# Exchange phase: query columns folded into the per-tile table gather, with the angle and log scratch buffers merged into existing storage

A Trainium2 kernel in raw Bass, reviewed for correctness before it was run.

## The reference

~~~python
import numpy as np
import jax
import jax.numpy as jnp
def _softmax(x, axis=-1):
    return jax.nn.softmax(x, axis=axis)
def _gelu(x):
    return jax.nn.gelu(x, approximate=True)
def _silu(x):
    return jax.nn.silu(x)
def _sigmoid(x):
    return jax.nn.sigmoid(x)
def _layernorm(x, axis=-1, eps=1e-05):
    m = jnp.mean(x, axis=axis, keepdims=True)
    v = jnp.var(x, axis=axis, keepdims=True)
    return (x - m) / jnp.sqrt(v + eps)
def _scatter_add(tgt, idx, src, axis=0):
    return tgt.at[idx].add(src)
def _segment_sum(src, seg, n):
    return jax.ops.segment_sum(src, seg, n)
kernel_name = 'mk_gnn_resnorm_d1_gnn_r8_62e729'
def setup_inputs(seed: int=0):
    np.random.seed(seed)
    _w = jnp.asarray
    def _rec_inputs():
        import jax
        import jax.numpy as jnp
        _gk = jax.random.key(seed)
        x = 7.22e-05 + 1 * jax.random.normal(jax.random.fold_in(_gk, 1), (6250, 256), jnp.float32)
        src = jax.random.randint(jax.random.fold_in(_gk, 2), (200000,), 0, 6250, jnp.int32)
        dst = jnp.minimum((6250 * jax.random.uniform(jax.random.fold_in(_gk, 3), (200000,)) ** 2.0).astype(jnp.int32), 49999)
        _o = jnp.argsort(dst, stable=True)
        src = src[_o]
        dst = dst[_o]
        edge_attr_5 = jax.random.uniform(jax.random.fold_in(_gk, 11), (200000, 5), jnp.float32, 0.0, 99.9996)
        node_type_19 = jax.random.randint(jax.random.fold_in(_gk, 13), (6250,), 0, 19, jnp.int32)
        return (x, src, dst, edge_attr_5, node_type_19)
    x, src, dst, edge_attr_5, node_type_19 = _rec_inputs()
    def _L0_gnn_setup():
        import jax, jax.numpy as jnp
        import numpy as np
        N = 4096
        E = 16384
        IN = 256
        OUT = 256
        TD = 32
        H = 4
        T = 19
        PROJ = OUT - 2 * TD
        DK = (OUT - TD) // H
        SQRT_DK = float(np.sqrt(DK))
        LN_EPS = 1e-05
        def time_emb(t, w, b):
            return jnp.cos(jnp.log(t + 1.0)[:, None] * w[None, :] + b[None, :])
        def typed_linear(x, W, b, node_type):
            out = jnp.zeros((x.shape[0], W.shape[2]), x.dtype)
            for t in range(W.shape[0]):
                out = jnp.where((node_type == t)[:, None], x @ W[t] + b[t], out)
            return out
        def seg_softmax(att, idx, n):
            m = jax.ops.segment_max(att, idx, num_segments=n)
            e = jnp.exp(att - m[idx])
            s = jax.ops.segment_sum(e, idx, num_segments=n)
            return e / (s[idx] + 1e-16)
        key = jax.random.key(seed)
        ks = jax.random.split(key, 8)
        x = jax.random.normal(ks[0], (N, IN), jnp.float32)
        node_type = jax.random.randint(ks[1], (N,), 0, T, jnp.int32)
        edge_index = jax.random.randint(ks[2], (2, E), 0, N, jnp.int32)
        times = jax.random.uniform(ks[3], (E, 3), jnp.float32, 0.0, 100.0)
        edge_attr = jnp.concatenate([times, node_type[edge_index[0]][:, None].astype(jnp.float32), node_type[edge_index[1]][:, None].astype(jnp.float32)], axis=1)
        s = 0.02
        Wk = jax.random.normal(ks[4], (T, IN, PROJ), jnp.float32) * s
        Wq = jax.random.normal(ks[5], (T, IN, PROJ), jnp.float32) * s
        Wv = jax.random.normal(ks[6], (T, IN, PROJ), jnp.float32) * s
        bk = jnp.zeros((T, PROJ), jnp.float32)
        bq = jnp.zeros((T, PROJ), jnp.float32)
        bv = jnp.zeros((T, PROJ), jnp.float32)
        Wa = jax.random.normal(ks[7], (T, 2 * OUT, IN), jnp.float32) * s
        ba = jnp.zeros((T, IN), jnp.float32)
        gamma = jnp.ones((T, IN), jnp.float32)
        beta = jnp.zeros((T, IN), jnp.float32)
        w_time = jnp.asarray(1.0 / 10 ** np.linspace(0, 1.5, TD), jnp.float32)
        b_time = jnp.zeros((TD,), jnp.float32)
        return dict(x=x, node_type=node_type, edge_index=edge_index, edge_attr=edge_attr, Wk=Wk, bk=bk, Wq=Wq, bq=bq, Wv=Wv, bv=bv, Wa=Wa, ba=ba, gamma=gamma, beta=beta, w_time=w_time, b_time=b_time)
    _L0_gnn_all = _L0_gnn_setup()
    _L0_gnn_in = {k: v for k, v in _L0_gnn_all.items() if k in ('Wk', 'bk', 'Wq', 'bq', 'Wv', 'bv', 'Wa', 'ba', 'gamma', 'beta', 'w_time', 'b_time')}
    del _L0_gnn_all
    return {'x': x, 'src': src, 'dst': dst, 'edge_attr_5': edge_attr_5, 'node_type_19': node_type_19, 'L0_gnn_Wk': _L0_gnn_in['Wk'], 'L0_gnn_bk': _L0_gnn_in['bk'], 'L0_gnn_Wq': _L0_gnn_in['Wq'], 'L0_gnn_bq': _L0_gnn_in['bq'], 'L0_gnn_Wv': _L0_gnn_in['Wv'], 'L0_gnn_bv': _L0_gnn_in['bv'], 'L0_gnn_Wa': _L0_gnn_in['Wa'], 'L0_gnn_ba': _L0_gnn_in['ba'], 'L0_gnn_gamma': _L0_gnn_in['gamma'], 'L0_gnn_beta': _L0_gnn_in['beta'], 'L0_gnn_w_time': _L0_gnn_in['w_time'], 'L0_gnn_b_time': _L0_gnn_in['b_time']}
def reference(x, src, dst, edge_attr_5, node_type_19, L0_gnn_Wk, L0_gnn_bk, L0_gnn_Wq, L0_gnn_bq, L0_gnn_Wv, L0_gnn_bv, L0_gnn_Wa, L0_gnn_ba, L0_gnn_gamma, L0_gnn_beta, L0_gnn_w_time, L0_gnn_b_time):
    import jax
    import jax.numpy as jnp
    def _L0_gnn_ref(x, node_type, edge_index, edge_attr, Wk, bk, Wq, bq, Wv, bv, Wa, ba, gamma, beta, w_time, b_time):
        import jax, jax.numpy as jnp
        import numpy as np
        N = 4096
        E = 16384
        IN = 256
        OUT = 256
        TD = 32
        H = 4
        T = 19
        PROJ = OUT - 2 * TD
        DK = (OUT - TD) // H
        SQRT_DK = float(np.sqrt(DK))
        LN_EPS = 1e-05
        def time_emb(t, w, b):
            return jnp.cos(jnp.log(t + 1.0)[:, None] * w[None, :] + b[None, :])
        def typed_linear(x, W, b, node_type):
            out = jnp.zeros((x.shape[0], W.shape[2]), x.dtype)
            for t in range(W.shape[0]):
                out = jnp.where((node_type == t)[:, None], x @ W[t] + b[t], out)
            return out
        def seg_softmax(att, idx, n):
            m = jax.ops.segment_max(att, idx, num_segments=n)
            e = jnp.exp(att - m[idx])
            s = jax.ops.segment_sum(e, idx, num_segments=n)
            return e / (s[idx] + 1e-16)
        row, col = (edge_index[0], edge_index[1])
        n = x.shape[0]
        K = typed_linear(x, Wk, bk, node_type)
        Q = typed_linear(x, Wq, bq, node_type)
        V = typed_linear(x, Wv, bv, node_type)
        e0 = time_emb(edge_attr[:, 0], w_time, b_time)
        e1 = time_emb(edge_attr[:, 1], w_time, b_time)
        e2 = time_emb(edge_attr[:, 2], w_time, b_time)
        def edge_msgs(Kn, Qn, Vn, ek, eq):
            k = jnp.concatenate([Kn, ek], axis=1).reshape(-1, H, DK)
            q = jnp.concatenate([Qn, eq], axis=1).reshape(-1, H, DK)
            att = jnp.einsum('ehd,ed->eh', k, q.sum(axis=1)) / SQRT_DK
            v = jnp.concatenate([Vn, ek], axis=1).reshape(-1, H, DK)
            return (att, v)
        att, v = edge_msgs(K[row], Q[col], V[row], e1, e2)
        att_i, v_i = edge_msgs(K[col], Q[row], V[col], e2, e1)
        att = seg_softmax(att, col, n)
        att_i = seg_softmax(att_i, row, n)
        res = (v * att[:, :, None]).reshape(-1, H * DK)
        res = jnp.concatenate([res, e0], axis=1)
        res_i = (v_i * att_i[:, :, None]).reshape(-1, H * DK)
        res_i = jnp.concatenate([res_i, e0], axis=1)
        agg = jax.ops.segment_sum(res, col, num_segments=n) + jax.ops.segment_sum(res_i, row, num_segments=n)
        h = jnp.concatenate([agg, agg], axis=1)
        o = typed_linear(h, Wa, ba, node_type)
        y = o + x
        mu = y.mean(axis=-1, keepdims=True)
        var = y.var(axis=-1, keepdims=True)
        yn = (y - mu) / jnp.sqrt(var + LN_EPS)
        return yn * gamma[node_type] + beta[node_type]
    edge_index = jnp.stack([src, dst])
    x = _layernorm(x + _L0_gnn_ref(x, node_type_19, edge_index, edge_attr_5, L0_gnn_Wk, L0_gnn_bk, L0_gnn_Wq, L0_gnn_bq, L0_gnn_Wv, L0_gnn_bv, L0_gnn_Wa, L0_gnn_ba, L0_gnn_gamma, L0_gnn_beta, L0_gnn_w_time, L0_gnn_b_time), axis=-1)
    return x
_drawn_inputs = setup_inputs
def setup_inputs(seed=0):
    import zlib
    import numpy as np
    out = dict(_drawn_inputs(seed))
    spreads = {'L0_gnn_bk': (0.0, 0.8),
     'L0_gnn_bq': (0.0, 0.8),
     'L0_gnn_bv': (0.0, 0.8),
     'L0_gnn_ba': (0.0, 0.8),
     'L0_gnn_gamma': (1.0, 0.2),
     'L0_gnn_beta': (0.0, 0.1),
     'L0_gnn_b_time': (0.0, 0.1)}
    factors = {'L0_gnn_Wk': 8.0, 'L0_gnn_Wq': 8.0, 'L0_gnn_Wv': 8.0}
    for name, (base, spread) in spreads.items():
        noise = np.random.default_rng([zlib.crc32(name.encode()), seed]).standard_normal(out[name].shape)
        drawn = base * np.exp(spread * noise) if base else spread * noise
        out[name] = jnp.asarray(drawn.astype(out[name].dtype))
    for name, factor in factors.items():
        out[name] = (out[name] * factor).astype(out[name].dtype)
    return out
~~~

## The kernel before

This version passed the check below.

Parts that the change does not touch are left out, as marked.

~~~python
import math
from contextlib import ExitStack
import numpy as np
import concourse.bass as bass
from concourse import mybir
F32 = mybir.dt.float32
BF16 = mybir.dt.bfloat16
F16 = mybir.dt.float16
I32 = mybir.dt.int32
ALU = mybir.AluOpType
ACT = mybir.ActivationFunctionType
AX = mybir.AxisListType.X
P = 128
MAGIC = 12582912.0
LOW = -1.0e38
PAD_LO = 128.0
LN_EPS = 1e-05
class Sizes:
    def __init__(self, x, dst, Wk, Wa, w_time):
        self.N, self.IN = x.shape
        self.E = dst.shape[0]
        self.T, _, self.PROJ = Wk.shape
# ... lines 23 to 72 left out
class Scope:
# ... lines 74 to 76 left out
    def sb(self, name, shape, dt=F32):
        return self.ctx.enter_context(self.nc.sbuf_tensor(f"{self.tag}_{name}", shape, dt))
    def pb(self, name, shape=(P, 512), dt=F32):
        return self.ctx.enter_context(self.nc.psum_tensor(f"{self.tag}_{name}", list(shape), dt))
    def sem(self, name):
        self.held.append(self.nc.alloc_semaphore(f"{self.tag}_{name}"))
# ... lines 83 to 112 left out
def projection_weights(nc, k, S, w, Wk, bk, Wq, bq, Wv, bv):
    KO = S.KW + S.DK
    for c in range(S.KC):
        r = slice(c * P, (c + 1) * P)
        nc.scalar.dma_start(w.Wqr[:, c, :, :], Wq[:, r, :].rearrange("t p n -> p t n")).then_inc(w.s_w, 16)
        nc.scalar.dma_start(w.W[:, c, :, 0:S.PROJ], Wv[:, r, :].rearrange("t p n -> p t n")).then_inc(w.s_w, 16)
        nc.scalar.dma_start(w.W[:, c, :, KO:S.TW], Wk[:, r, :].rearrange("t p n -> p t n")).then_inc(w.s_w, 16)
    nc.scalar.dma_start(w.bias[:, :, 0:S.PROJ], bc(bv, 0, P)).then_inc(w.s_w, 16)
    nc.scalar.dma_start(w.bias[:, :, KO:S.TW], bc(bk, 0, P)).then_inc(w.s_w, 16)
    nc.scalar.dma_start(w.bqr[:], bc(bq, 0, P)).then_inc(w.s_w, 16)
def group_nodes(nc, k, S, ntype, slots, w, *params):
    T, NO, CN, NTT, N = S.T, S.NO, S.CN, S.NTT, S.N
    RN = N - CN * P
    per = 512 // NO
    parts = [(t, min(t + per, T)) for t in range(0, T, per)]
    with ExitStack() as ctx:
# ... lines 129 to 149 left out
        NIN = 16 * ((CN > 0) + (RN > 0))
# ... lines 151 to 241 left out
def project(nc, k, S, x, w, table, joint):
    H, DK, PROJ, T, KC, B, NBT, N, IN = S.H, S.DK, S.PROJ, S.T, S.KC, S.B, S.NBT, S.N, S.IN
    TAIL = PROJ - (H - 1) * DK
    WN, QO = S.TW, S.KW
    RB = 4
    RK = 3
    with ExitStack() as ctx:
# ... lines 249 to 267 left out
        def _(pool):
            last_node = nc.gpsimd.to_reg(N - 1)
            def gathers(n):
                if n >= RB:
                    pool.wait_ge(s_xT, 2 * (n - RB + 1))
# ... lines 273 to 320 left out
        def _(act):
            for n in range(NBT):
                for j in range(2):
                    act.wait_ge(s_xT, 2 * n + j + 1)
                    if n >= 2:
                        act.wait_ge(s_p, (n - 1) * B)
                    nc.scalar.activation(xT[n % 2][:, 2 * j:2 * j + 2, :], pT[n % 2][j][:], ACT.Copy).then_inc(s_xTc, 1)
        @block.vector
        def _(dve):
            link, _ = chain(dve, s_dve)
            dve.wait_ge(s_w, 16 * (3 * KC + 3))
            for to, of in ((W, Wqr), (bias, bqr)):
# ... lines 333 to 340 left out
                if to is W:
                    nc.vector.memset(W[:, :, :, PROJ:QO], 0.0).then_inc(s_wq, 1)
            link(nc.vector.memset(bias[:, :, PROJ:QO], 0.0))
            flat = bias[:].rearrange("p t n -> p (t n)")
            for n in range(NBT):
# ... lines 346 to 348 left out
                for j in range(B):
                    dve.wait_ge(s_p, n * B + j + 1)
                    nc.vector.tensor_tensor(kv[n % RK][:, j, :], pP[j][:, 0:WN], flat[:, bass.ds(types[j] * WN, WN)], ALU.add).then_inc(s_kv, 1)
def one_hots(nc, S, k, oh_lo, oh_hi, piece, ramp_hi, par, col):
    for d in range(2):
# ... lines 354 to 356 left out
def sort_edges(nc, k, S, src, dst, edge_attr, recs, otile1, bys):
    CT, SG, NO = S.CT, S.SG, S.NO
# ... lines 359 to 374 left out
def count_owners(nc, k, S, src, dst, edge_attr, recs, otile1, tails, own, piece, inval, ln, ramp_hi, oh_lo, oh_hi, tri, sel, block4, base):
    CT, CE, REST, SG, NO, NT = S.CT, S.CE, S.REST, S.SG, S.NO, S.NT
    NG = CT // SG
    LN = S.LN
    TC = -(-NT // 4)
    assert TC <= 512
    with ExitStack() as ctx:
# ... lines 382 to 491 left out
        def _(pe):
            pe.wait_ge(s_c, 3)
            nc.tensor.matmul(pH[0][:, 0:LN * NO], zero[:, 0:P], zero[:], start=True, stop=True)
            nc.tensor.matmul(pH[1][:, 0:LN * NO], zero[:, 0:P], zero[:], start=True, stop=True).then_inc(s_h, 1)
            with pe.Fori(0, NG // 2) as i:
                for par in range(2):
# ... lines 498 to 503 left out
            for d in range(2):
                pe.wait_ge(s_hc, d + 1)
                nc.tensor.matmul(pO[0][:, 0:NO], k.below[:], tot[:, d, :], start=True, stop=True)
                nc.tensor.matmul(pO[1][:, 0:NO], k.ones[:], tot[:, d, :], start=True, stop=True).then_inc(s_o, 1)
                pe.wait_ge(s_oc, d + 1)
                for n in range(4):
# ... lines 510 to 512 left out
def place_edges(nc, k, S, recs, bys, tails, own, piece, inval, ln, ramp_hi, oh_lo, oh_hi, tri, sel, block4, base):
    CT, SG, NO, NT, REC, LN = S.CT, S.SG, S.NO, S.NT, S.REC, S.LN
    NG = CT // SG
    U = 4
    LO = LN * NO
    with ExitStack() as ctx:
# ... lines 519 to 561 left out
        def _(act):
            def stage(g, par):
                nc.scalar.activation(own_g[:, par], own[:, :, bass.ds(g * SG, SG)], ACT.Copy)
                nc.scalar.activation(piece_g[:, par, 0:4 * SG].rearrange("p (d a t) -> p d a t", d=2, a=2), piece[:, :, :, bass.ds(g * SG, SG)], ACT.Copy).then_inc(s_stage, 1)
            def transposed(n, u):
                act.wait_ge(s_tps, n + 1)
                nc.scalar.activation(t_lo[:, u % 2], pT[:], ACT.Copy).then_inc(s_tlo, 1)
            def counters(d, n):
                act.wait_ge(s_cnt[d], n + 1)
                nc.scalar.activation(whole[:, d, :], pC[d][:, 0:LO], ACT.Copy, scale=1.0 / 512, bias=MAGIC).then_inc(s_whole, 1)
                act.wait_ge(s_whole, 2 * n + d + 1)
                nc.scalar.activation(cur[:, d, 0, :], whole[:, d, :], ACT.Copy, scale=128.0, bias=-128.0 * MAGIC).then_inc(s_cur[d], 1)
            act.wait_ge(s_addr, 1)
            stage(0, 0)
# ... lines 576 to 578 left out
            def body(g, par, i, more):
# ... lines 580 to 585 left out
                nc.scalar.activation(rec[:, par, :, S.LO], piece[:, 0, 0, bass.ds(g * SG, SG)], ACT.Copy)
                nc.scalar.activation(rec[:, par, :, S.SRC], own[:, 1, bass.ds(g * SG, SG)], ACT.Copy).then_inc(s_rec, 1)
                for u in range(U):
                    if u < U - 1:
# ... lines 590 to 595 left out
        def _(pe):
# ... lines 597 to 606 left out
            def spread(g, par, u):
                pe.wait_ge(s_rows, g + 1)
                for b in range(2):
                    pe.wait_ge(s_eq[b], U * g + u)
                    nc.tensor.matmul(pB[b][:], sel[:, u % 2 * 4 + u // 2 * 2 + b, :], rows[:, par],
                                     start=True, stop=True).then_inc(s_b[b], 1)
            def look_up(g, par, u):
                d, n = u % 2, U * g + u
# ... lines 615 to 627 left out
            for d in range(2):
                nc.tensor.matmul(pC[d][:, 0:LO], k.ident[:], base[:, d].rearrange("p l o -> p (l o)"), start=True, stop=True).then_inc(s_cnt[d], 1)
            owner_rows(0, 0)
            transposes(0, 0, 0)
# ... lines 632 to 647 left out
        def _(dve):
# ... lines 649 to 654 left out
            PER = 5
# ... lines 656 to 715 left out
def angle_table(nc, k, S, s, w_time, b_time, blk):
    G, TD, REC = S.G, S.TD, S.REC
# ... lines 718 to 723 left out
    def _(sp):
        sp.dma_start(wb[:, 0:TD], w_time.unsqueeze(0)).then_inc(s_w, 16)
        sp.dma_start(wb[:, TD:2 * TD], b_time.unsqueeze(0)).then_inc(s_w, 16)
        sp.wait_ge(s_blk, 1)
        for t in range(G):
            r = t * REC
            for word, col in ((0, 1), (1, 2), (2, 0)):
                sp.dma_start(blk[r + word:r + word + 1, t * F3 + col * TD:t * F3 + (col + 1) * TD], wb[:, 0:TD]).then_inc(s_w, 16)
            sp.dma_start(blk[r + S.ONE:r + S.ONE + 1, t * F3:(t + 1) * F3], bq[:]).then_inc(s_w, 16)
        sp.wait_ge(s_w, 32 + 64 * G)
    @block.vector
    def _(dve):
        link, _ = chain(dve, s_dve)
        link(nc.vector.memset(blk[:], 0.0))
        dve.wait_ge(s_w, 32)
        link(nc.vector.tensor_scalar(wb[:, 0:2 * TD], wb[:, 0:2 * TD], 1.0 / (2 * math.pi), None, ALU.mult))
        nc.vector.tensor_scalar(bq[:].rearrange("p (a b) -> p a b", a=3), bc(wb[:, TD:2 * TD], 1, 3), 0.25, None, ALU.add).then_inc(s_blk, 1)
def ring(j, size):
    return j % size
def turn_of(i, j, size, period):
    return (period // size) * i + j // size
def exchange(nc, k, S, w_time, b_time, table, recs, spill, mid, runs, bys):
    NT, G, DK, PROJ, TD, H, NO, N, RC, REC = S.NT, S.G, S.DK, S.PROJ, S.TD, S.H, S.NO, S.N, S.RC, S.REC
    NS = NT // G
    GW = 2 * PROJ + DK
    KE = PROJ + TD
    VK = 2 * PROJ
    QT = DK - TD
    F3 = 3 * TD
    HG = G // 2
    XT = HG * F3
    RW = TD + S.TW + TD
    RQ = TD + S.KW
    R = 3
    PER = 12
    TAIL = NS - NS // PER * PER
    NOW = S.NOW
    assert TAIL >= 4
    with ExitStack() as ctx:
        s = Scope(nc, ctx, "exch")
        blk = s.sb("blk", [G * REC, G * F3])
        with ExitStack() as ctx2:
            angle_table(nc, k, S, Scope(nc, ctx2, "blk"), w_time, b_time, blk)
        tab = s.sb("tab", [P, NO, GW])
        row = [s.sb(f"row{n}", [P, G, RW]) for n in range(R)]
        kc = [s.sb(f"kc{n}", [P, G, KE]) for n in range(2)]
        pb = [s.sb(f"pb{n}", [P, G, RC]) for n in range(R)]
        rec = [s.sb(f"rec{n}", [P, G, REC]) for n in range(4)]
        at = [s.sb(f"at{n}", [P, G, H + 1]) for n in range(2)]
        of = [s.sb(f"of{n}", [P, G], I32) for n in range(R)]
        lob = [s.sb(f"lob{n}", [P, G], BF16) for n in range(2)]
        oh = s.sb("oh", [P, P, G], BF16)
        ohT = [s.sb(f"ohT{n}", [P, G, P]) for n in range(2)]
        logT = s.sb("logT", [G * REC, P])
        turns = s.sb("turns", [P, 2, HG, F3])
        frac = s.sb("frac", [P, G, F3])
        pG = [s.pb(f"pG{n}") for n in range(3)]
        pQ = [s.pb(f"pQ{n}", [P, G, DK]) for n in range(2)]
        pO = s.pb("pO", [P, G, P], BF16)
        pX = s.pb("pX")
        pU = [pX[:, 0:XT].rearrange("p (t f) -> p t f", f=F3), s.pb("pU", [P, HG, F3])[:]]
        (s_tab, s_oh, s_ot, s_otc, s_gat, s_ev, s_own, s_att, s_dve, s_sco, s_clr, s_turn, s_lob, s_of, s_lt, s_ltc, s_sin, s_sinv, s_q) = [
            s.sem(n) for n in ("tab", "oh", "ot", "otc", "gat", "ev", "own", "att", "dve", "sco", "clr", "turn", "lob", "of",
                               "lt", "ltc", "sin", "sinv", "q")]
        s_u, s_tu, s_fr, s_as = [[s.sem(f"{n}{h}") for h in range(2)] for n in ("u", "tu", "fr", "as")]
        s_row, s_v, s_mid, s_fwd = [[s.sem(f"{n}{h}") for h in range(R)] for n in ("row", "v", "mid", "fwd")]
        s_rec = [s.sem(f"rec{h}") for h in range(4)]
        block = ctx.enter_context(nc.Block())
        recs_v = recs.rearrange("(p c) f -> p c f", p=P)
        NTAB = 16 * 3 * (1 + (NO > 1))
        def rounds(eng, step):
            with eng.Fori(0, NS // PER) as i:
                for j in range(PER):
                    step(PER * i + j, i, j, 4)
            for j in range(TAIL):
                step(NS - TAIL + j, NS // PER, j, TAIL - 1 - j)
        @block.sync
        def _(sp):
            def records(n, j):
                q = ring(j, 4)
                sp.dma_start(rec[q][:], recs_v[:, bass.ds(n * G, G), :]).then_inc(s_rec[q], 16)
            for n in range(4):
                records(n, n)
            for a, b, c in ((0, PROJ, 0), (S.KW + DK, S.TW, PROJ), (S.KW, S.KW + DK, VK)):
                if NO > 1:
                    sp.dma_start(tab[:, 0:NO - 1, c:c + b - a],
                                 table[0:(NO - 1) * P, a:b].rearrange("(o p) f -> p o f", p=P)).then_inc(s_tab, 16)
                sp.wait_ge(s_clr, 1)
                sp.dma_start(tab[0:S.LAST, NO - 1, c:c + b - a], table[(NO - 1) * P:N, a:b]).then_inc(s_tab, 16)
            def step(n, i, j, left):
                h, q = ring(j, 2), ring(j, R)
                if left >= 4:
                    sp.wait_ge(s_own, n + 1)
                    records(n + 4, j + 4)
                sp.wait_ge(s_sinv, n + 1)
                sp.dma_start(spill[:, bass.ds(n * G, G), :], row[q][:, :, 0:2 * TD + PROJ]).then_inc(s_v[q], 16)
                sp.wait_ge(s_att, n + 1)
                sp.dma_start(runs[:, bass.ds(n * G, G), :], at[h][:]).then_inc(s_as[h], 16)
                sp.wait_ge(s_sco, n + 1)
# ... lines 823 to 830 left out
        def _(pool):
            last_node = nc.gpsimd.to_reg(N - 1)
            last_slot = nc.gpsimd.to_reg(P * S.NT - 1)
            def gathers(n, i, j):
                q = ring(j, R)
                pool.wait_ge(s_of, n + 1)
                pool.wait_ge(s_v[q], 16 * turn_of(i, j, R, PER))
# ... lines 838 to 842 left out
            def scatters(n, q):
                pool.wait_ge(s_sco, n + 1)
                pool.sem_inc(s_turn, 1)
                for t in range(NOW):
                    forward(nc, S, pb[q], t, bys, last_slot).then_inc(s_fwd[q], 16)
            def step(n, i, j, left):
                if left >= 2:
                    pool.wait_ge(s_sco, n)
                    gathers(n + 2, i, j + 2)
                scatters(n, ring(j, R))
            gathers(0, 0, 0)
            gathers(1, 0, 1)
            rounds(pool, step)
            for q in range(R):
                pool.wait_ge(s_fwd[q], 16 * NOW * (-(-(NS - q) // R)))
        @block.scalar
        def _(act):
            def lows(n, i, j):
                q = ring(j, 4)
                act.wait_ge(s_rec[q], 16 * (turn_of(i, j, 4, PER) + 1))
                act.wait_ge(s_oh, n - 1 if not isinstance(n, int) else max(n - 1, 0))
                nc.scalar.activation(lob[ring(j, 2)][:], rec[q][:, :, S.LO], ACT.Copy).then_inc(s_lob, 1)
            def sources(n, i, j):
                q = ring(j, R)
                act.wait_ge(s_row[q], 16 * G * turn_of(i, j, R, PER))
                nc.scalar.activation(of[q][:], rec[ring(j, 4)][:, :, S.SRC], ACT.Copy).then_inc(s_of, 1)
            def owners(n, i, j):
                h, q, r = ring(j, 2), ring(j, 4), ring(j, R)
                act.wait_ge(s_mid[r], 16 * turn_of(i, j, R, PER))
                act.wait_ge(s_fwd[r], 16 * NOW * turn_of(i, j, R, PER))
                act.wait_ge(s_as[h], 16 * turn_of(i, j, 2, PER))
                nc.scalar.activation(pb[r][:, :, S.SLOTC].bitcast(I32), rec[q][:, :, S.SLOT].bitcast(I32), ACT.Copy)
                nc.scalar.activation(pb[r][:, :, S.SC + H:S.SC + H + 1], rec[q][:, :, S.SRC:S.SRC + 1], ACT.Copy)
                nc.scalar.activation(at[h][:, :, H:H + 1], rec[q][:, :, S.OWN:S.OWN + 1], ACT.Copy).then_inc(s_own, 1)
            def whole_turns(n):
                for u in range(2):
                    act.wait_ge(s_u[u], n + 1)
                    act.wait_ge(s_fr[u], n)
                    nc.scalar.activation(turns[:, u], pU[u], ACT.Copy, bias=MAGIC).then_inc(s_tu[u], 1)
            def gathered(n, j):
                h, q = ring(j, 2), ring(j, R)
                act.wait_ge(s_sco, n - 1 if not isinstance(n, int) else max(n - 1, 0))
                for t in range(G):
                    act.wait_ge(s_gat, n * G + t + 1)
                    nc.scalar.activation(pb[q][:, t, 0:PROJ], pG[t % 3][:, 0:PROJ], ACT.Copy)
                    nc.scalar.activation(kc[h][:, t, 0:PROJ], pG[t % 3][:, PROJ:VK], ACT.Copy).then_inc(s_ev, 1)
            def transposed(n, j):
                act.wait_ge(s_ot, n + 1)
                if not (isinstance(n, int) and n < 2):
                    act.wait_ge(s_q, n - 1)
                nc.scalar.activation(ohT[ring(j, 2)][:], pO[:], ACT.Copy).then_inc(s_otc, 1)
                act.wait_ge(s_lt, n + 1)
                nc.scalar.activation(logT[:], pX[0:G * REC, XT:XT + P], ACT.Copy).then_inc(s_ltc, 1)
            def cosines(n, i, j):
                h, q = ring(j, 2), ring(j, R)
                r = row[q]
                act.wait_ge(s_fr[1], n + 1)
                nc.scalar.activation(pb[q][:, :, PROJ:PROJ + 2 * TD], frac[:, :, 0:2 * TD], ACT.Sin, scale=-2 * math.pi)
                nc.scalar.activation(kc[h][:, :, PROJ:KE], frac[:, :, 0:TD], ACT.Sin, scale=-2 * math.pi)
                act.wait_ge(s_row[q], 16 * G * (turn_of(i, j, R, PER) + 1))
                nc.scalar.activation(r[:, :, RW - TD:RW], frac[:, :, 2 * TD:F3], ACT.Sin, scale=-2 * math.pi).then_inc(s_sin, 1)
                nc.scalar.activation(r[:, :, 0:TD], frac[:, :, TD:2 * TD], ACT.Sin, scale=-2 * math.pi)
                nc.scalar.activation(r[:, :, TD + PROJ:RQ], frac[:, :, 2 * TD:F3], ACT.Sin, scale=-2 * math.pi).then_inc(s_sinv, 1)
            def step(n, i, j, left):
                if left >= 1:
                    whole_turns(n + 1)
                    owners(n + 1, i, j + 1)
                    gathered(n + 1, j + 1)
                if left >= 3:
                    lows(n + 3, i, j + 3)
                    sources(n + 3, i, j + 3)
                if left >= 2:
                    transposed(n + 2, j + 2)
                if left >= 1:
                    cosines(n + 1, i, j + 1)
            for n in range(2):
                lows(n, 0, n)
                sources(n, 0, n)
            transposed(0, 0)
            lows(2, 0, 2)
            sources(2, 0, 2)
            whole_turns(0)
            owners(0, 0, 0)
            gathered(0, 0)
            transposed(1, 1)
            cosines(0, 0, 0)
            rounds(act, step)
        @block.tensor
        def _(pe):
            def transposes(n, i, j):
                q = ring(j, 4)
                pe.wait_ge(s_oh, n + 1)
                pe.wait_ge(s_otc, n)
                pe.wait_ge(s_rec[q], 16 * (turn_of(i, j, 4, PER) + 1))
                pe.wait_ge(s_fr[0], n)
                for t in range(G):
                    last = nc.tensor.transpose(pO[:, t, :], oh[:, :, t], k.ident_b[:])
                last.then_inc(s_ot, 1)
                nc.tensor.transpose(pX[0:G * REC, XT:XT + P], rec[q][:].rearrange("p t f -> p (t f)"), k.ident[:]).then_inc(s_lt, 1)
            def angles(n):
                pe.wait_ge(s_ltc, n + 1)
                for u in range(2):
                    pe.wait_ge(s_fr[u], n)
                    nc.tensor.matmul(pU[u].rearrange("p t f -> p (t f)"), logT[:], blk[:, u * XT:(u + 1) * XT],
                                     start=True, stop=True).then_inc(s_u[u], 1)
            def gathers(n, j):
                _, tiles = nc.values_load_multi_w_load_instructions(
                    k.otile[0][0:1, bass.ds(n * G, G)], engines=[nc.tensor.engine], min_val=0, max_val=NO - 1,
                    skip_runtime_bounds_check_because="an owner's tile")
                flat = tab[:].rearrange("p o f -> p (o f)")
                pe.wait_ge(s_otc, n + 1)
                for t in range(G):
                    if t < 3:
                        pe.wait_ge(s_ev, n * G)
                    else:
                        pe.wait_ge(s_ev, n * G + t - 2)
                    nc.tensor.matmul(pG[t % 3][:, 0:VK], ohT[ring(j, 2)][:, t, :], flat[:, bass.ds(tiles[t] * GW, VK)],
                                     start=True, stop=True).then_inc(s_gat, 1)
                return tiles
            def queries(n, j, tiles):
                flat = tab[:].rearrange("p o f -> p (o f)")
                pe.wait_ge(s_att, n)
                for t in range(G):
                    last = nc.tensor.matmul(pQ[0][:, t, :], ohT[ring(j, 2)][:, t, :], flat[:, bass.ds(tiles[t] * GW + VK, DK)],
                                            start=True, stop=True)
                last.then_inc(s_q, 1)
            def step(n, i, j, left):
                if left >= 1:
                    angles(n + 1)
                    tiles = gathers(n + 1, j + 1)
                if left >= 2:
                    transposes(n + 2, i, j + 2)
                if left >= 1:
                    queries(n + 1, j + 1, tiles)
            transposes(0, 0, 0)
            pe.wait_ge(s_tab, NTAB)
            angles(0)
            tiles = gathers(0, 0)
            transposes(1, 0, 1)
            queries(0, 0, tiles)
            rounds(pe, step)
        @block.vector
        def _(dve):
            nc.vector.memset(tab[:, NO - 1, :], 0.0).then_inc(s_clr, 1)
            for q in range(R):
                nc.vector.memset(pb[q][:, :, S.RCW:RC], 0.0)
            def own_one_hots(n, j):
                h = ring(j, 2)
                dve.wait_ge(s_lob, n + 1)
                dve.wait_ge(s_ot, n)
                nc.vector.tensor_tensor(oh[:], bc(lob[h][:], 1, P), k.ramp16[:, :, 0:G], ALU.is_equal).then_inc(s_oh, 1)
            def parts_of_turns(n):
                dve.wait_ge(s_sinv, n)
                for u in range(2):
                    dve.wait_ge(s_tu[u], n + 1)
                    nc.vector.scalar_tensor_tensor(out=frac[:, u * HG:(u + 1) * HG, :], in0=turns[:, u], scalar=MAGIC, in1=pU[u],
                                                   op0=ALU.subtract, op1=ALU.subtract).then_inc(s_fr[u], 1)
            def step(n, i, j, left):
                h, q = ring(j, 2), ring(j, R)
                link, n_link = chain(dve, s_dve, n * 3)
                if left >= 2:
                    own_one_hots(n + 2, j + 2)
                if left >= 1:
                    parts_of_turns(n + 1)
                c = kc[h]
                rq = row[q][:, :, RQ:RQ + DK]
                re = row[q][:, :, RW - TD:RW]
                rk = row[q][:, :, RQ + DK:RW].rearrange("p t (h f) -> p t h f", h=H)
                ck = c[:].rearrange("p t (h f) -> p t h f", h=H)
                dve.wait_ge(s_sin, n + 1)
                dve.wait_ge(s_own, n + 1)
                dve.wait_ge(s_ev, (n + 1) * G)
                nc.vector.tensor_copy(pQ[1][:, :, 0:QT], rq[:, :, 0:QT])
                nc.vector.tensor_tensor(pQ[1][:, :, QT:DK], rq[:, :, QT:DK], re, ALU.add)
                dve.wait_ge(s_q, n + 1)
                link(nc.vector.tensor_tensor(pQ[0][:, :, QT:DK], pQ[0][:, :, QT:DK], c[:, :, PROJ:KE], ALU.add))
                link(nc.vector.tensor_tensor(rk, rk, bc(pQ[0][:], 2, H), ALU.mult))
                nc.vector.tensor_reduce(at[h][:, :, 0:H], rk, op=ALU.add, axis=AX).then_inc(s_att, 1)
                link(nc.vector.tensor_tensor(ck, ck, bc(pQ[1][:], 2, H), ALU.mult))
                nc.vector.tensor_reduce(pb[q][:, :, S.SC:S.SC + H], ck, op=ALU.add, axis=AX).then_inc(s_sco, 1)
                assert n_link[0] == 3
            own_one_hots(0, 0)
            own_one_hots(1, 1)
            parts_of_turns(0)
            rounds(dve, step)
def forward(nc, S, pb, t, bys, last_slot):
    return nc.gpsimd.indirect_dma_start(bys, bass.IndirectOffsetOnAxis(pb[:, t, S.SLOTC:S.SLOTC + 1].bitcast(I32), 0), pb[:, t, :], None,
                                        bounds_check=last_slot, oob_is_err=False)
def softmax(nc, k, S, d, att_d, keys, alpha_d, mid=None, bys=None):
    TP, SPn, H, NT2 = S.TP, S.SP, S.H, S.NT2
    C = TP * P
    SCALE = 1.0 / math.sqrt(S.DK)
    with ExitStack() as ctx:
# ... lines 1036 to 1058 left out
        NIN = 1 + 2 * (SPn > 1)
# ... lines 1060 to 1105 left out
        def _(act):
# ... lines 1107 to 1111 left out
            for h in range(H):
                act.wait_ge(s_sub, h + 1)
                nc.scalar.activation(a[:, h, :], a[:, h, :], ACT.Exp, scale=SCALE).then_inc(s_exp, 1)
        @block.vector
        def _(dve):
# ... lines 1117 to 1155 left out
def to_runs(nc, k, S, s, d, crd, keys, att_d, load=None):
    NT, H, NB = S.NT, S.H, S.NB
    NK = -(-NB * 32 // P)
# ... lines 1159 to 1215 left out
    def _(act):
# ... lines 1217 to 1221 left out
        for n, bs in enumerate(loads):
            act.wait_ge(s_t, n + 1)
            nc.scalar.activation(attT[:, bs[0]:bs[0] + len(bs), :], pA[n % 2][:, 0:len(bs), :], ACT.Copy).then_inc(s_c, 1)
def weights(nc, k, S, d, alpha_d, al, tiles=None, of=None):
    NB, H = S.NB, S.H
    with ExitStack() as ctx2:
# ... lines 1228 to 1234 left out
        def _(sp):
            sp.dma_start(alT[:], alpha_d.rearrange("(b t) h e -> (t h) b e", t=32)).then_inc(s_i, 16)
            if tiles is not None:
                sp.dma_start(tiles[:], of).then_inc(s_o, 16)
                sp.wait_ge(s_o, 16)
        @block.tensor
# ... lines 1241 to 1249 left out
        def _(act):
            for n, bs in enumerate(loads):
                act.wait_ge(s_t, n + 1)
                nc.scalar.activation(al[:, bs[0] * 32:(bs[-1] + 1) * 32, :].rearrange("p t h -> p (t h)"),
                                     pA[n % 2][:, 0:len(bs), :].rearrange("p b e -> p (b e)"), ACT.Copy).then_inc(s_c, 1)
def aggregate(nc, k, S, s2, d, rows_v, head, al, total, crd=None, mid=None, bys=None):
    NT, G, DK, H, VW, NO = S.NT, S.G, S.DK, S.H, S.VW, S.NO
    NS = NT // G
    AW = VW + H
    HG = G // 2
    row = [s2.sb(f"row{n}", [P, G, AW]) for n in range(4)]
    WT = G if bys is not None else G - 2
# ... lines 1262 to 1265 left out
    SETS = 1 if bys is not None else 2
# ... lines 1267 to 1271 left out
    SKIP = S.AHEAD if bys is not None else 0
# ... lines 1273 to 1287 left out
    def _(pool):
# ... lines 1289 to 1296 left out
        else:
            def step(n, j, i, left):
                pool.wait_ge(s_v[j], 16 * (i + 1))
                r = row[j][:, WT:G, head:head + H * DK].rearrange("p t (h f) -> p t h f", h=H)
                nc.gpsimd.tensor_tensor(r, r, bc(al[:, bass.ds(n * G + WT, G - WT), :], 3, DK), ALU.mult).then_inc(s_wp, 1)
            rounds(pool, step)
    @block.sync
    def _(sp):
# ... lines 1305 to 1317 left out
        else:
            def step(n, j, i, left):
                if left >= 4:
                    sp.wait_ge(s_p, (n + 2) * HG)
                    load(nc.sync, n + 4, j)
            rounds(sp, step)
    @block.tensor
    def _(pe):
        def step(n, j, i, left):
            h = j % 2
            pe.wait_ge(s_oh, n + 1)
# ... lines 1329 to 1332 left out
            for t in range(G):
                if t % 2 == 0:
                    pe.wait_ge(s_add, n * HG + t // 2 + 1)
                last = nc.tensor.matmul(pS[j % SETS * HG + t // 2][:, 0:AW], oh[h][:, t, :], row[j][:, t, :],
                                        start=(t % 2 == 0), stop=(t % 2 == 1))
# ... lines 1338 to 1341 left out
    def _(act):
        def step(n, j, i, left):
            h = j % 2
            nc.scalar.activation(neg[h][:], k.lo[:, bass.ds(n * G, G)], ACT.Copy, scale=-1.0).then_inc(s_neg, 1)
            if bys is not None:
                nc.scalar.activation(pF[j][:], al[:, bass.ds(n * G, G), :], ACT.Copy).then_inc(s_f, 1)
            nc.scalar.activation(row[j][:, :, VW:AW], al[:, bass.ds(n * G, G), :], ACT.Copy).then_inc(s_al, 1)
            act.wait_ge(s_neg, n + 1)
            for t in range(G):
                last = nc.scalar.activation(off[:, t, :], k.ramp[:], ACT.Abs, bias=neg[h][:, t:t + 1])
            last.then_inc(s_off, 1)
            act.wait_ge(s_off, n + 1)
            act.wait_ge(s_p, n * HG)
            if bys is not None and left >= 2:
                load(nc.scalar, n + 2, (j + 2) % 4)
            nc.scalar.activation(oh[h][:], off[:], ACT.Relu, bias=1.0, scale=-1.0).then_inc(s_oh, 1)
        rounds(act, step)
    @block.vector
    def _(dve):
        nc.vector.memset(den[:], 0.0).then_inc(s_p, HG)
        nc.vector.memset(total[:], 0.0).then_inc(s_add, SETS * HG)
        def weigh(n, j, i):
            dve.wait_ge(s_v[j], 16 * (i + 1))
# ... lines 1365 to 1368 left out
            else:
                factor = al[:, bass.ds(n * G, WT), :]
            nc.vector.tensor_tensor(r, r, bc(factor, 3, DK), ALU.mult).then_inc(s_w, 1)
        def add(n, j):
            _, tiles = nc.values_load_multi_w_load_instructions(
                k.otile[d][0:1, bass.ds(n * G, G)], engines=[nc.vector.engine], min_val=0, max_val=NO - 1,
                skip_runtime_bounds_check_because="an owner's tile")
            for q in range(HG):
                dve.wait_ge(s_p, (n + 1) * HG + q + 1)
                dve.wait_ge(s_add, n * HG + SETS * HG + q)
                o = total[:, bass.ds(tiles[2 * q] * AW, AW)]
                nc.vector.tensor_tensor(o, o, pS[j % SETS * HG + q][:, 0:AW], ALU.add).then_inc(s_add, 1)
        def step(n, j, i, left):
            if left >= 1:
                weigh(n + 1, (j + 1) % 4, i + (j == 3))
            add(n, j)
        weigh(0, 0, 0)
        rounds(dve, step)
        dve.wait_ge(s_add, NS * HG + SETS * HG)
        link, _ = chain(dve, s_den)
        sums = total[:].rearrange("p (o f) -> p o f", f=AW)
# ... lines 1390 to 1400 left out
def store_sums(nc, k, S, total, joint, W, Wa):
    OUT, NO, N, OC = S.OUT, S.NO, S.N, S.OC
    AW = S.VW + S.H
# ... lines 1404 to 1426 left out
def output(nc, k, S, W, joint, ba, gamma, beta, out):
    T, OUT, IN, B, NBT, N, OC = S.T, S.OUT, S.IN, S.B, S.NBT, S.N, S.OC
    RB = 4
    with ExitStack() as ctx:
# ... lines 1431 to 1454 left out
        def _(sp):
            sp.dma_start(bias[:], ba.unsqueeze(0)).then_inc(s_b, 16)
            for j, of in enumerate((gamma, beta)):
                sp.dma_start(par[:, :, j * IN:(j + 1) * IN], bc(of, 0, P)).then_inc(s_par, 16)
# ... lines 1459 to 1461 left out
        def _(pool):
            last_node = nc.gpsimd.to_reg(N - 1)
            def gathers(n):
                if n >= RB:
                    pool.wait_ge(s_z, n - RB + 1)
# ... lines 1467 to 1486 left out
        def _(pe):
# ... lines 1488 to 1500 left out
            for n in range(NBT):
# ... lines 1502 to 1507 left out
                for j in range(B):
# ... lines 1509 to 1514 left out
                    nc.tensor.matmul(pP[h][j // 2][:, j % 2, :], k.ones[0:1, :], flat[:, bass.ds(types[j] * IN, IN)],
                                     start=False, stop=True).then_inc(s_p, 1)
        @block.scalar
        def _(act):
            def turned(n):
                for j in range(2):
                    act.wait_ge(s_aT, 2 * n + j + 1)
                    if n >= 2:
                        act.wait_ge(s_p, (n - 1) * B)
                    nc.scalar.activation(aT[n % 2][:, 2 * j:2 * j + 2, :], pT[n % 2][j][:], ACT.Copy).then_inc(s_aTc, 1)
            turned(0)
            for m in range(NBT + 1):
# ... lines 1527 to 1591 left out
def gnn_resnorm(nc, x, src, dst, edge_attr_5, node_type_19, Wk, bk, Wq, bq, Wv, bv, Wa, ba, gamma, beta, w_time, b_time, out):
    Scope.held = []
    S = Sizes(x, dst, Wk, Wa, w_time)
    slots = nc.dram_tensor("slots", [P * S.NTT, 1], I32, kind="Internal").ap()
    joint = nc.dram_tensor("joint", [S.N, S.OUT + S.IN], F32, kind="Internal").ap()
    table = nc.dram_tensor("table", [S.N, S.TW], F32, kind="Internal").ap()
    recs = nc.dram_tensor("recs", [P * S.NT, S.REC], F32, kind="Internal").ap()
    spill = nc.dram_tensor("spill", [P, S.NT, S.VW], F32, kind="Internal").ap()
    mid = nc.dram_tensor("mid", [P, S.NT, S.RC], F32, kind="Internal").ap()
    bys = nc.dram_tensor("bys", [P * S.NT, S.RC], F32, kind="Internal").ap()
    runs = nc.dram_tensor("runs", [P, S.NT, S.H + 1], F32, kind="Internal").ap()
    otile1 = nc.dram_tensor("otile1", [1, S.NT], I32, kind="Internal").ap()
    keys = [nc.dram_tensor(f"keys{d}", [S.NT2, P], F32, kind="Internal").ap() for d in range(2)]
    att = [nc.dram_tensor(f"att{d}", [S.NT2, S.H, P], F32, kind="Internal").ap() for d in range(2)]
    alpha = [nc.dram_tensor(f"alpha{d}", [S.NT2, S.H, P], F32, kind="Internal").ap() for d in range(2)]
    with ExitStack() as ctx:
# ... lines 1608 to 1629 left out
        with ExitStack() as ctx2:
# ... lines 1631 to 1636 left out
            AW = S.VW + S.H
# ... lines 1638 to 1658 left out
            with ExitStack() as ctx3:
# ... lines 1660 to 1667 left out
                W = k.acc0[:, 0:S.OC * S.T * S.IN].rearrange("p (c t n) -> p c t n", c=S.OC, t=S.T)
# ... lines 1669 to 1672 left out
_INS = ["x", "src", "dst", "edge_attr_5", "node_type_19", "L0_gnn_Wk", "L0_gnn_bk", "L0_gnn_Wq", "L0_gnn_bq", "L0_gnn_Wv",
        "L0_gnn_bv", "L0_gnn_Wa", "L0_gnn_ba", "L0_gnn_gamma", "L0_gnn_beta", "L0_gnn_w_time", "L0_gnn_b_time"]
def kernel(**inputs):
# ... lines 1676 to 1679 left out
    for name in _INS:
        a = np.ascontiguousarray(inputs[name])
        arrays[f"in_{name}"] = a
        args.append(nc.dram_tensor(f"in_{name}", a.shape, mybir.dt.from_np(a.dtype), kind="ExternalInput").ap())
    out = nc.dram_tensor("out_x", inputs["x"].shape, F32, kind="ExternalOutput").ap()
# ... lines 1685 to 1688 left out
~~~

## The change

The exchange phase gathered each owner's value and key columns with one set of matmuls and its query columns with a second set. This version lays the table tile out as value, query, key, so one 440-column matmul per edge tile fetches all three; ScalarE evacuates query and key together into `kc` and then copies the query part into `pQ[0]`. To pay for the wider `kc`, the separate `turns` buffer is dropped and the rounded turns go straight into `frac`. `logT` moves onto the constant `k.below`, which is no longer needed by then.

~~~diff
--- before.py
+++ after.py
@@ -765,18 +765,17 @@
         with ExitStack() as ctx2:
             angle_table(nc, k, S, Scope(nc, ctx2, "blk"), w_time, b_time, blk)
         tab = s.sb("tab", [P, NO, GW])
         row = [s.sb(f"row{n}", [P, G, RW]) for n in range(R)]
-        kc = [s.sb(f"kc{n}", [P, G, KE]) for n in range(2)]
+        kc = [s.sb(f"kc{n}", [P, G, DK + KE]) for n in range(2)]
         pb = [s.sb(f"pb{n}", [P, G, RC]) for n in range(R)]
         rec = [s.sb(f"rec{n}", [P, G, REC]) for n in range(4)]
         at = [s.sb(f"at{n}", [P, G, H + 1]) for n in range(2)]
         of = [s.sb(f"of{n}", [P, G], I32) for n in range(R)]
         lob = [s.sb(f"lob{n}", [P, G], BF16) for n in range(2)]
         oh = s.sb("oh", [P, P, G], BF16)
         ohT = [s.sb(f"ohT{n}", [P, G, P]) for n in range(2)]
-        logT = s.sb("logT", [G * REC, P])
-        turns = s.sb("turns", [P, 2, HG, F3])
+        logT = k.below[0:G * REC, :]
         frac = s.sb("frac", [P, G, F3])
         pG = [s.pb(f"pG{n}") for n in range(3)]
         pQ = [s.pb(f"pQ{n}", [P, G, DK]) for n in range(2)]
         pO = s.pb("pO", [P, G, P], BF16)
@@ -789,9 +788,9 @@
         s_row, s_v, s_mid, s_fwd = [[s.sem(f"{n}{h}") for h in range(R)] for n in ("row", "v", "mid", "fwd")]
         s_rec = [s.sem(f"rec{h}") for h in range(4)]
         block = ctx.enter_context(nc.Block())
         recs_v = recs.rearrange("(p c) f -> p c f", p=P)
-        NTAB = 16 * 3 * (1 + (NO > 1))
+        NTAB = 16 * 2 * (1 + (NO > 1))
         def rounds(eng, step):
             with eng.Fori(0, NS // PER) as i:
                 for j in range(PER):
                     step(PER * i + j, i, j, 4)
@@ -803,9 +802,9 @@
                 q = ring(j, 4)
                 sp.dma_start(rec[q][:], recs_v[:, bass.ds(n * G, G), :]).then_inc(s_rec[q], 16)
             for n in range(4):
                 records(n, n)
-            for a, b, c in ((0, PROJ, 0), (S.KW + DK, S.TW, PROJ), (S.KW, S.KW + DK, VK)):
+            for a, b, c in ((0, PROJ, 0), (S.KW, S.TW, PROJ)):
                 if NO > 1:
                     sp.dma_start(tab[:, 0:NO - 1, c:c + b - a],
                                  table[0:(NO - 1) * P, a:b].rearrange("(o p) f -> p o f", p=P)).then_inc(s_tab, 16)
                 sp.wait_ge(s_clr, 1)
@@ -877,29 +876,33 @@
             def whole_turns(n):
                 for u in range(2):
                     act.wait_ge(s_u[u], n + 1)
                     act.wait_ge(s_fr[u], n)
-                    nc.scalar.activation(turns[:, u], pU[u], ACT.Copy, bias=MAGIC).then_inc(s_tu[u], 1)
+                    nc.scalar.activation(frac[:, u * HG:(u + 1) * HG, :], pU[u], ACT.Copy, bias=MAGIC).then_inc(s_tu[u], 1)
             def gathered(n, j):
                 h, q = ring(j, 2), ring(j, R)
                 act.wait_ge(s_sco, n - 1 if not isinstance(n, int) else max(n - 1, 0))
                 for t in range(G):
                     act.wait_ge(s_gat, n * G + t + 1)
                     nc.scalar.activation(pb[q][:, t, 0:PROJ], pG[t % 3][:, 0:PROJ], ACT.Copy)
-                    nc.scalar.activation(kc[h][:, t, 0:PROJ], pG[t % 3][:, PROJ:VK], ACT.Copy).then_inc(s_ev, 1)
+                    nc.scalar.activation(kc[h][:, t, 0:DK + PROJ], pG[t % 3][:, PROJ:GW], ACT.Copy).then_inc(s_ev, 1)
+            def queries(n, j):
+                act.wait_ge(s_ev, (n + 1) * G)
+                act.wait_ge(s_att, n)
+                nc.scalar.activation(pQ[0][:], kc[ring(j, 2)][:, :, 0:DK], ACT.Copy).then_inc(s_q, 1)
             def transposed(n, j):
                 act.wait_ge(s_ot, n + 1)
                 if not (isinstance(n, int) and n < 2):
-                    act.wait_ge(s_q, n - 1)
+                    act.wait_ge(s_gat, (n - 1) * G)
                 nc.scalar.activation(ohT[ring(j, 2)][:], pO[:], ACT.Copy).then_inc(s_otc, 1)
                 act.wait_ge(s_lt, n + 1)
-                nc.scalar.activation(logT[:], pX[0:G * REC, XT:XT + P], ACT.Copy).then_inc(s_ltc, 1)
+                nc.scalar.activation(logT, pX[0:G * REC, XT:XT + P], ACT.Copy).then_inc(s_ltc, 1)
             def cosines(n, i, j):
                 h, q = ring(j, 2), ring(j, R)
                 r = row[q]
                 act.wait_ge(s_fr[1], n + 1)
                 nc.scalar.activation(pb[q][:, :, PROJ:PROJ + 2 * TD], frac[:, :, 0:2 * TD], ACT.Sin, scale=-2 * math.pi)
-                nc.scalar.activation(kc[h][:, :, PROJ:KE], frac[:, :, 0:TD], ACT.Sin, scale=-2 * math.pi)
+                nc.scalar.activation(kc[h][:, :, DK + PROJ:DK + KE], frac[:, :, 0:TD], ACT.Sin, scale=-2 * math.pi)
                 act.wait_ge(s_row[q], 16 * G * (turn_of(i, j, R, PER) + 1))
                 nc.scalar.activation(r[:, :, RW - TD:RW], frac[:, :, 2 * TD:F3], ACT.Sin, scale=-2 * math.pi).then_inc(s_sin, 1)
                 nc.scalar.activation(r[:, :, 0:TD], frac[:, :, TD:2 * TD], ACT.Sin, scale=-2 * math.pi)
                 nc.scalar.activation(r[:, :, TD + PROJ:RQ], frac[:, :, 2 * TD:F3], ACT.Sin, scale=-2 * math.pi).then_inc(s_sinv, 1)
@@ -914,8 +917,9 @@
                 if left >= 2:
                     transposed(n + 2, j + 2)
                 if left >= 1:
                     cosines(n + 1, i, j + 1)
+                    queries(n + 1, j + 1)
             for n in range(2):
                 lows(n, 0, n)
                 sources(n, 0, n)
             transposed(0, 0)
@@ -925,8 +929,9 @@
             owners(0, 0, 0)
             gathered(0, 0)
             transposed(1, 1)
             cosines(0, 0, 0)
+            queries(0, 0)
             rounds(act, step)
         @block.tensor
         def _(pe):
             def transposes(n, i, j):
@@ -942,9 +947,9 @@
             def angles(n):
                 pe.wait_ge(s_ltc, n + 1)
                 for u in range(2):
                     pe.wait_ge(s_fr[u], n)
-                    nc.tensor.matmul(pU[u].rearrange("p t f -> p (t f)"), logT[:], blk[:, u * XT:(u + 1) * XT],
+                    nc.tensor.matmul(pU[u].rearrange("p t f -> p (t f)"), logT, blk[:, u * XT:(u + 1) * XT],
                                      start=True, stop=True).then_inc(s_u[u], 1)
             def gathers(n, j):
                 _, tiles = nc.values_load_multi_w_load_instructions(
                     k.otile[0][0:1, bass.ds(n * G, G)], engines=[nc.tensor.engine], min_val=0, max_val=NO - 1,
@@ -955,32 +960,21 @@
                     if t < 3:
                         pe.wait_ge(s_ev, n * G)
                     else:
                         pe.wait_ge(s_ev, n * G + t - 2)
-                    nc.tensor.matmul(pG[t % 3][:, 0:VK], ohT[ring(j, 2)][:, t, :], flat[:, bass.ds(tiles[t] * GW, VK)],
+                    nc.tensor.matmul(pG[t % 3][:, 0:GW], ohT[ring(j, 2)][:, t, :], flat[:, bass.ds(tiles[t] * GW, GW)],
                                      start=True, stop=True).then_inc(s_gat, 1)
-                return tiles
-            def queries(n, j, tiles):
-                flat = tab[:].rearrange("p o f -> p (o f)")
-                pe.wait_ge(s_att, n)
-                for t in range(G):
-                    last = nc.tensor.matmul(pQ[0][:, t, :], ohT[ring(j, 2)][:, t, :], flat[:, bass.ds(tiles[t] * GW + VK, DK)],
-                                            start=True, stop=True)
-                last.then_inc(s_q, 1)
             def step(n, i, j, left):
                 if left >= 1:
                     angles(n + 1)
-                    tiles = gathers(n + 1, j + 1)
+                    gathers(n + 1, j + 1)
                 if left >= 2:
                     transposes(n + 2, i, j + 2)
-                if left >= 1:
-                    queries(n + 1, j + 1, tiles)
             transposes(0, 0, 0)
             pe.wait_ge(s_tab, NTAB)
             angles(0)
-            tiles = gathers(0, 0)
+            gathers(0, 0)
             transposes(1, 0, 1)
-            queries(0, 0, tiles)
             rounds(pe, step)
         @block.vector
         def _(dve):
             nc.vector.memset(tab[:, NO - 1, :], 0.0).then_inc(s_clr, 1)
@@ -994,9 +988,10 @@
             def parts_of_turns(n):
                 dve.wait_ge(s_sinv, n)
                 for u in range(2):
                     dve.wait_ge(s_tu[u], n + 1)
-                    nc.vector.scalar_tensor_tensor(out=frac[:, u * HG:(u + 1) * HG, :], in0=turns[:, u], scalar=MAGIC, in1=pU[u],
+                    part = frac[:, u * HG:(u + 1) * HG, :]
+                    nc.vector.scalar_tensor_tensor(out=part, in0=part, scalar=MAGIC, in1=pU[u],
                                                    op0=ALU.subtract, op1=ALU.subtract).then_inc(s_fr[u], 1)
             def step(n, i, j, left):
                 h, q = ring(j, 2), ring(j, R)
                 link, n_link = chain(dve, s_dve, n * 3)
@@ -1007,16 +1002,16 @@
                 c = kc[h]
                 rq = row[q][:, :, RQ:RQ + DK]
                 re = row[q][:, :, RW - TD:RW]
                 rk = row[q][:, :, RQ + DK:RW].rearrange("p t (h f) -> p t h f", h=H)
-                ck = c[:].rearrange("p t (h f) -> p t h f", h=H)
+                ck = c[:, :, DK:DK + KE].rearrange("p t (h f) -> p t h f", h=H)
                 dve.wait_ge(s_sin, n + 1)
                 dve.wait_ge(s_own, n + 1)
                 dve.wait_ge(s_ev, (n + 1) * G)
                 nc.vector.tensor_copy(pQ[1][:, :, 0:QT], rq[:, :, 0:QT])
                 nc.vector.tensor_tensor(pQ[1][:, :, QT:DK], rq[:, :, QT:DK], re, ALU.add)
                 dve.wait_ge(s_q, n + 1)
-                link(nc.vector.tensor_tensor(pQ[0][:, :, QT:DK], pQ[0][:, :, QT:DK], c[:, :, PROJ:KE], ALU.add))
+                link(nc.vector.tensor_tensor(pQ[0][:, :, QT:DK], pQ[0][:, :, QT:DK], c[:, :, DK + PROJ:DK + KE], ALU.add))
                 link(nc.vector.tensor_tensor(rk, rk, bc(pQ[0][:], 2, H), ALU.mult))
                 nc.vector.tensor_reduce(at[h][:, :, 0:H], rk, op=ALU.add, axis=AX).then_inc(s_att, 1)
                 link(nc.vector.tensor_tensor(ck, ck, bc(pQ[1][:], 2, H), ALU.mult))
                 nc.vector.tensor_reduce(pb[q][:, :, S.SC:S.SC + H], ck, op=ALU.add, axis=AX).then_inc(s_sco, 1)
~~~

## The check

The check is the build for the chip, then a run in the instruction-level simulator with its race detector on. The run must end, and the outputs must be finite and agree with the reference within bounds. The ways it can end:

A. it passes
B. a data race: two accesses to the same memory (SBUF, PSUM or DRAM) that nothing orders, a PSUM bank conflict among them
C. a semaphore race: a wait that different increments can meet, or an increment or clear that is not ordered with a wait and can change what the wait sees
D. deadlock or hang: instructions wait on each other for ever, whether the build finds the cycle, the simulator stops, or the run times out
E. NaN or inf turns up in an output or on the way
F. wrong values: finite, but they differ from the reference by more than the check allows
G. a read of memory that was never written or still holds another tile's data, or an access out of bounds
H. the build refuses the kernel: no space, an operand or instruction that the hardware rules do not allow, or a check of the builder such as low-precision accumulation
I. the chip stops the program with an error

## The review, before the run

Numbers used: PROJ=192, DK=56, TD=32, H=4. The code gives KE=224, VK=384, GW=440. The bank limits on `pO` and `pX` point to G=8, so HG=4 and XT=384.

**Layout.** `Wk` fills `KO:S.TW` with KO=KW+DK, so table columns `S.KW:S.TW` are query (56) then key (192). The new tuple `(S.KW, S.TW, PROJ)` puts the query at 192:248 of `tab` and the key at 248:440. `pG[t % 3][:, PROJ:GW]` is 248 wide and matches `kc[h][:, t, 0:DK + PROJ]`. The angle part moves to `DK + PROJ:DK + KE`, and `ck` starts at DK. These agree. A 440-column fp32 output fits one 512-column bank.

**`s_tab`.** There are two column groups with two DMAs each, so 4×16=64, and `NTAB` is 16·2·2=64.

**`pQ[0]`.** ScalarE now writes it and VectorE updates and reads it. `act.wait_ge(s_att, n)` holds the write until step n-1 has read it; the multiply on `rk` is linked before the reduction that raises `s_att`. VectorE waits `s_q, n + 1` before touching it. After `s_att` VectorE uses only `pQ[1]`, a different bank. The eight PSUM tensors each need their own bank, as before.

**`kc`.** ScalarE reads back its own copies behind `act.wait_ge(s_ev, (n + 1) * G)`, so the same-engine read after write is covered. Reuse two steps later waits on `s_sco`, and VectorE reaches that increment only after `s_q`.

**`ohT`.** The gather is now its only reader. `transposed(n)` waits `s_gat, (n - 1) * G`, which means gathers(n-2), the previous user of that parity, has finished.

**Transitive order lost with the PE queries.** PE `transposes(n+2)` still has `s_oh`, `s_otc`, `s_rec` and `s_fr[0]`. The log copy out of `pX` is covered by `s_ltc` in `angles(n+1)`, issued earlier in the same PE step.

**Deadlock.** In ScalarE step n, `queries(n+1)` needs `s_att` = n+1, from VectorE step n. That step needs `s_q` = n+1, `s_sinv` = n+1 and `s_lob` = n+3, all from ScalarE step n-1 or the prologue. It also needs `s_tu` = n+2 from `whole_turns(n+1)`, earlier in the same ScalarE step. Its `s_ot` = n+2 comes from the previous PE step. No cycle. The prologue supplies `queries(0, 0)` and the tail runs `queries` under `left >= 1`, so every step gets one increment.

**`frac`.** ScalarE writes the rounded value, VectorE subtracts in place after `s_tu`, and ScalarE takes the sine after `s_fr[1]`. `act.wait_ge(s_fr[u], n)` orders the next ScalarE write after the VectorE write. The remaining edge is `whole_turns(n+1)` overwriting what `cosines(n)` read. Neither `s_u` nor `s_fr` covers it, only ScalarE program order. The Trainium skill's ScalarE and PSUM pages describe that queue as strict FIFO, so an earlier read precedes a later write. This is a write after read on one engine, not the unsafe read after write. It is the place that deserves the least trust, because it depends on the race detector accepting program order there.

**`k.below`.** It serves as a 128×128 stationary operand beside `tot`. `tot` also pairs with `k.ones`, which multiplies fp32 biases in `output`, so `k.below` should be fp32. Its shown use, `count_owners`, is in an earlier block. A hidden later use would give wrong values, but the max-only softmax and the one-hot aggregation show no need for a prefix matrix. WAR on it inside the loop is as before: `s_lt` follows `angles` in PE order.

**Space.** Before: 14336 (`kc`) + 3072 (`turns`) + 512 (`logT`) = 17920 bytes per partition. After: 2·8·280·4 = 17920. Identical.

**Operands and numerics.** `scalar_tensor_tensor` takes one SBUF and one PSUM input, and in-place use has identical patterns. Rounding with `MAGIC` in fp32 is unchanged. Query values make two extra fp32 copies, which lose nothing. All `kc` and `pQ[0]` columns are written before use.

Chances: A 80, B 8, C 1, D 3, E 1, F 4, G 1, H 2, I 0.
Forecast: A

## The result

The version failed with a data race.

~~~text
RaceCondition: Single-core race (core 0)
WRITE(exch_frac) without proper synchronization with prior op READ(exch_frac) which is Activation instruction #1846, but this WRITE is only synchronized with Activation instructions through #1845.
Prior Instruction I-6502 : ACT Activation wait:S[exch_fr1]>=1 out=[dt.float32@exch_pb0_set+192:[[2112, 128], [264, 8], [1, 64]]] in=[dt.float32@exch_frac_set:[[768, 128], [96, 8], [1, 64]], 0, -6.283185307179586, 0] func=ActivationFunctionType.Sin 
Current Instruction I-6524 : ACT Activation wait:S[exch_fr0]>=R[Activation_tmp_6521] out=[dt.float32@exch_frac_set:[[768, 128], [1, 384]]] in=[dt.float32@exch_pX_set:[[512, 128], [1, 384]], 12582912, 1, 0] func=ActivationFunctionType.Copy  update:S[exch_tu0]++1
~~~

## The repair

A later version passed the same check. Against the failing version:

~~~diff
--- before.py
+++ after.py
@@ -868,18 +868,19 @@
             def owners(n, i, j):
                 h, q, r = ring(j, 2), ring(j, 4), ring(j, R)
                 act.wait_ge(s_mid[r], 16 * turn_of(i, j, R, PER))
                 act.wait_ge(s_fwd[r], 16 * NOW * turn_of(i, j, R, PER))
                 act.wait_ge(s_as[h], 16 * turn_of(i, j, 2, PER))
                 nc.scalar.activation(pb[r][:, :, S.SLOTC].bitcast(I32), rec[q][:, :, S.SLOT].bitcast(I32), ACT.Copy)
                 nc.scalar.activation(pb[r][:, :, S.SC + H:S.SC + H + 1], rec[q][:, :, S.SRC:S.SRC + 1], ACT.Copy)
                 nc.scalar.activation(at[h][:, :, H:H + 1], rec[q][:, :, S.OWN:S.OWN + 1], ACT.Copy).then_inc(s_own, 1)
             def whole_turns(n):
+                act.wait_ge(s_sinv, n)
                 for u in range(2):
                     act.wait_ge(s_u[u], n + 1)
                     act.wait_ge(s_fr[u], n)
                     nc.scalar.activation(frac[:, u * HG:(u + 1) * HG, :], pU[u], ACT.Copy, bias=MAGIC).then_inc(s_tu[u], 1)
             def gathered(n, j):
                 h, q = ring(j, 2), ring(j, R)
                 act.wait_ge(s_sco, n - 1 if not isinstance(n, int) else max(n - 1, 0))
                 for t in range(G):
                     act.wait_ge(s_gat, n * G + t + 1)
~~~

## Why

The fault is a write after read on `frac` inside ScalarE, with no semaphore between the read and the write.

Before the change, VectorE alone wrote `frac`, in `parts_of_turns`, and `dve.wait_ge(s_sinv, n)` held that write until ScalarE's last sine of the previous step had finished. ScalarE's rounding went to `turns`, so it could run ahead safely. The change dropped `turns` and made `whole_turns` write `frac[:, u * HG:(u + 1) * HG, :]` itself. `frac` now has an earlier writer, ScalarE, and the `s_sinv` guard stayed with the later one, VectorE.

**The two instructions.** The prior read waits `S[exch_fr1]>=1`, reads 64 columns of `frac` and writes `exch_pb0_set+192`. With PROJ = 192 and 2·TD = 64, that is the first sine of `cosines(0, 0, 0)`, before the loop.

The write has bias 12582912 (`MAGIC`), source `exch_pX` and 384 contiguous elements (HG·F3 = 4·96), so it is the u = 0 half of `whole_turns`. Its wait value is in a register, so it lies inside the `Fori`. After `cosines(0, 0, 0)` ScalarE issues `queries(0, 0)`. The loop's first step, i = 0 and j = 0, then opens with `whole_turns(1)`, which is the first later write of `frac`.

**What that write knows about ScalarE.**
- `act.wait_ge(s_u[u], n + 1)` needs `s_u[0]` = 2, from PE's `angles(1)`. That waited for `s_ltc` = 2, raised by the `logT` copy at the end of `transposed(1, 1)`.
- `act.wait_ge(s_fr[u], n)` needs `s_fr[0]` = 1, from VectorE's `parts_of_turns(0)`. That follows ScalarE's first rounding, which is older still.

The `logT` copy is the last activation before the first sine. That fits the message: the write is synchronized "through #1845" and the sine is #1846. Matching #1845 to the `logT` copy is inferred from code order, since the tool does not name it.

**Every trip has the same gap.** `whole_turns(n+1)` learns of `transposed(n+1)` through `s_u`, and of `cosines(n-1)` through `s_fr` and VectorE's `s_sinv` wait. Neither reaches `cosines(n)`. The u = 1 half lacks the same edge; the report names only the first pair.

**The repair.** It adds one line at the head of `whole_turns`: `act.wait_ge(s_sinv, n)`. The last of the five sines in `cosines(n)` raises `s_sinv` to n+1, so `whole_turns(n+1)` now starts after all five reads. Standing before the `u` loop, the line covers both halves.

It cannot deadlock, because the increment comes from an activation issued earlier on the same engine, and for n = 0 the wait is met at once. It is a cure: the write now waits for the completion of the reads it would overwrite.

The wider `kc`, the new `tab` layout, `NTAB`, ScalarE's `queries`, the changed `ohT` wait and `logT` on `k.below` have no part in the fault. The repair leaves them alone, and the repaired version passed the same check.

The evidence does not settle whether the failing version would have computed wrong numbers, nor what the extra wait costs in time.

## On a chip

Harm on a chip is not shown. The Trainium skill's PSUM page calls the ScalarE queue strict FIFO, which favours the older read, but its ScalarE page says back-to-back activations overlap by about 93 ns, and neither gives a guarantee for a write after a read on that engine. In the code, the `pQ[0]` copy of `queries` also stands between the last sine and the write, so damage looks unlikely, but this is inference.

## The review in hindsight

The review found the exact edge, "`whole_turns(n+1)` overwriting what `cosines(n)` read", and saw that neither `s_u` nor `s_fr` covers it. It called this the place deserving least trust, then chose A and gave B a chance of 8.

The step that went wrong is "strict FIFO, so an earlier read precedes a later write". That takes queue order as showing, without support, that the earlier read is complete before the later write starts, and assumes the race detector accepts program order. The claim was also credited to the ScalarE page, whose relevant statement is that back-to-back activations overlap.

The same review had just accepted `act.wait_ge(s_ev, (n + 1) * G)` as the thing that makes ScalarE's read of its own copies safe. The kernel shows that habit elsewhere too, in `act.wait_ge(s_whole, 2 * n + d + 1)` and `act.wait_ge(s_off, n + 1)`. Those are reads after writes, but they show that the kernel does not rely on program order alone within one engine at those places.

The diff also showed the loss directly: `dve.wait_ge(s_sinv, n)` guarded the only writer of `frac`, and the new writer on ScalarE ran before it. Following `s_u` back through `s_ltc` to the `logT` copy ends one activation short of the first sine.

## What to carry to other kernels

When two buffers are merged, list every writer of the surviving one and check that the wait guarding its reuse stands before the first writer, not only before the old one. The race detector reported a write after a read on one engine although program order put the read first, so under this check look for a semaphore path for such a pair as well. To test for one, follow each wait before the write back to the last instruction of that same engine it proves finished, and compare that with the last reader.
